# Start-up and pipeline rework: identity folded into the weight pick, unit-wise loads for the first two batches, first adapter split moved to ScalarE and VectorE, low-rank mix issued one unit later

A Trainium2 kernel in raw Bass, reviewed for correctness before it was run.

## The reference

~~~python
import numpy as np
import jax
import jax.numpy as jnp
def _softmax(x, axis=-1):
    return jax.nn.softmax(x, axis=axis)
def _gelu(x):
    return jax.nn.gelu(x, approximate=True)
def _silu(x):
    return jax.nn.silu(x)
def _sigmoid(x):
    return jax.nn.sigmoid(x)
def _layernorm(x, axis=-1, eps=1e-05):
    m = jnp.mean(x, axis=axis, keepdims=True)
    v = jnp.var(x, axis=axis, keepdims=True)
    return (x - m) / jnp.sqrt(v + eps)
def _scatter_add(tgt, idx, src, axis=0):
    return tgt.at[idx].add(src)
def _segment_sum(src, seg, n):
    return jax.ops.segment_sum(src, seg, n)
kernel_name = 'mk_cond_resid_d2_seqx_r2_7e80f1'
def setup_inputs(seed: int=0):
    np.random.seed(seed)
    _w = jnp.asarray
    def _rec_inputs():
        import jax
        import jax.numpy as jnp
        _rk = jax.random.key(seed)
        x = -7.109e-05 + 0.9999 * jax.random.normal(jax.random.fold_in(_rk, 1), (64, 128, 2048), jnp.float32)
        _lenS = 128 - jax.random.randint(jax.random.fold_in(_rk, 7), (64,), 0, max(1, 128 // 4) + 1, jnp.int32)
        _lenS2 = 128 - jax.random.randint(jax.random.fold_in(_rk, 8), (64,), 0, max(1, 128 // 4) + 1, jnp.int32)
        itok_B_0_15 = jax.random.randint(jax.random.fold_in(_rk, 11), (64,), 0, 16, jnp.int32)
        itok_B_4_50 = jax.random.randint(jax.random.fold_in(_rk, 12), (64,), 4, 51, jnp.int32)
        return (x, itok_B_0_15, itok_B_4_50)
    x, itok_B_0_15, itok_B_4_50 = _rec_inputs()
    def _L0_cond_setup():
        import jax, jax.numpy as jnp
        import numpy as np
        NUM_CONDITIONS = 16
        IN_CH = 128
        OUT_CH = 128
        B = 64
        T = 2048
        key = jax.random.key(seed)
        k_x, k_w, k_c = jax.random.split(key, 3)
        x = jax.random.normal(k_x, (B, IN_CH, T), dtype=jnp.float32)
        bound = float(np.sqrt(6.0 / IN_CH))
        weights = jax.random.uniform(k_w, (NUM_CONDITIONS, IN_CH, OUT_CH), dtype=jnp.float32, minval=-bound, maxval=bound)
        condition = jax.random.randint(k_c, (B,), 0, NUM_CONDITIONS, dtype=jnp.int64)
        return {'x': x, 'weights': weights, 'condition': condition}
    _L0_cond_all = _L0_cond_setup()
    _L0_cond_in = {k: v for k, v in _L0_cond_all.items() if k in ('weights',)}
    del _L0_cond_all
    def _L1_cond_setup():
        import jax, jax.numpy as jnp
        import numpy as np
        RANK = 16
        ALPHA = 16.0
        SCALING = ALPHA / RANK
        key = jax.random.key(seed)
        k1, k2, k3, k4 = jax.random.split(key, 4)
        batch, n_tok, d_in, d_out, n_adapters, rank = (8, 1024, 2048, 2048, 64, RANK)
        x = jax.random.normal(k1, (batch, n_tok, d_in), dtype=jnp.float32)
        A = jax.random.normal(k2, (n_adapters, d_out, rank), dtype=jnp.float32) * 0.02
        B = jax.random.normal(k3, (n_adapters, rank, d_in), dtype=jnp.float32)
        adapter_ids = jax.random.randint(k4, (batch,), 0, n_adapters, dtype=jnp.int32)
        return {'x': x, 'A': A, 'B': B, 'adapter_ids': adapter_ids}
    _L1_cond_all = _L1_cond_setup()
    _L1_cond_in = {k: v for k, v in _L1_cond_all.items() if k in ('A', 'B')}
    del _L1_cond_all
    return {'x': x, 'itok_B_0_15': itok_B_0_15, 'itok_B_4_50': itok_B_4_50, 'L0_cond_weights': _L0_cond_in['weights'], 'L1_cond_A': _L1_cond_in['A'], 'L1_cond_B': _L1_cond_in['B']}
def reference(x, itok_B_0_15, itok_B_4_50, L0_cond_weights, L1_cond_A, L1_cond_B):
    import jax
    import jax.numpy as jnp
    def _L0_cond_ref(x, weights, condition):
        import jax, jax.numpy as jnp
        import numpy as np
        NUM_CONDITIONS = 16
        IN_CH = 128
        OUT_CH = 128
        B = 64
        T = 2048
        W = weights[condition]
        return jnp.einsum('bct,bcd->bdt', x, W)
    def _L1_cond_ref(x, A, B, adapter_ids):
        import jax, jax.numpy as jnp
        import numpy as np
        RANK = 16
        ALPHA = 16.0
        SCALING = ALPHA / RANK
        B_req = B[adapter_ids]
        A_req = A[adapter_ids]
        Bx = jnp.einsum('bni,bri->bnr', x, B_req)
        out = jnp.einsum('bnr,bor->bno', Bx, A_req)
        return out * SCALING
    x = x + _L0_cond_ref(x, L0_cond_weights, itok_B_0_15)
    x = x + _L1_cond_ref(x, L1_cond_A, L1_cond_B, itok_B_4_50)
    return x
_drawn_inputs = setup_inputs
def setup_inputs(seed=0):
    import zlib
    import numpy as np
    out = dict(_drawn_inputs(seed))
    spreads = {}
    factors = {}
    for name, (base, spread) in spreads.items():
        noise = np.random.default_rng([zlib.crc32(name.encode()), seed]).standard_normal(out[name].shape)
        drawn = base * np.exp(spread * noise) if base else spread * noise
        out[name] = jnp.asarray(drawn.astype(out[name].dtype))
    for name, factor in factors.items():
        out[name] = (out[name] * factor).astype(out[name].dtype)
    return out
~~~

## The kernel before

This version passed the check below.

~~~python
from contextlib import ExitStack
import concourse.bass as bass
from concourse import mybir
F32 = mybir.dt.float32
F32R = mybir.dt.float32r
I32 = mybir.dt.int32
ALU = mybir.AluOpType
AX = mybir.AxisListType
P = 128
BATCHES, CHANNELS, TIME = 64, 128, 2048
CONDITIONS = 16
RANK = 16
HL = 2 * RANK
UNIT = 512
UNITS = TIME // UNIT
CHUNKS = UNIT // P
BLOCK = 32
STRIDE = TIME // BLOCK
BODY = 4
TURNS = BATCHES // BODY
SLOTS = BODY * UNITS
AHEAD = 2
BEHIND = UNITS
B_FOLD = TIME // 256
A_PARTS = 4
A_BLOCKS = STRIDE // A_PARTS
def live(count):
    return not (isinstance(count, int) and count <= 0)
def cond_lora_residual(nc, x, cond_ids, adapter_ids, weights, lora_a, lora_b, out):
    a_dram = lora_a.rearrange("n (p j) r -> n p (j r)", j=STRIDE)
    b_dram = lora_b.rearrange("n r (h f) -> n (r h) f", h=B_FOLD)
    with ExitStack() as ctx:
        def sbuf(name, shape, dtype=F32):
            return ctx.enter_context(nc.sbuf_tensor(name, shape, dtype))
        def psum(name):
            return ctx.enter_context(nc.psum_tensor(name, [P, UNIT], F32))
        def sem(name):
            return ctx.enter_context(nc.semaphore(name))
        ident = sbuf("ident", [P, P])
        m_all = sbuf("m_all", [P, CONDITIONS, P])
        ids = sbuf("ids", [1, 2, BATCHES], I32)
        x_in = [sbuf(f"x_in{k}", [P, TIME]) for k in range(BODY)]
        x_out = [sbuf(f"x_out{k}", [P, TIME]) for k in range(BODY)]
        a_raw = [sbuf(f"a_raw{i}", [P, STRIDE, RANK]) for i in range(2)]
        b_raw = [sbuf(f"b_raw{k}", [P, TIME // B_FOLD]) for k in range(BODY)]
        xt_hi = [sbuf(f"xt_hi{u}", [P, UNIT], F32R) for u in range(UNITS)]
        xt_lo = [sbuf(f"xt_lo{u}", [P, UNIT], F32R) for u in range(UNITS)]
        a_hl = [sbuf(f"a_hl{i}", [P, STRIDE, HL], F32R) for i in range(2)]
        at_part = [sbuf(f"at_part{i}", [P, A_BLOCKS, BLOCK]) for i in range(2)]
        at = [sbuf(f"at{i}", [P, TIME], F32R) for i in range(2)]
        bt = [sbuf(f"bt{i}", [P, UNITS * CHUNKS, HL], F32R) for i in range(2)]
        m_sel = [sbuf(f"m_sel{i}", [P, P]) for i in range(2)]
        y_t = sbuf("y_t", [P, P])
        y_rows = [sbuf(f"y_rows{i}", [P, P]) for i in range(2)]
        g = [sbuf(f"g{i}", [P, P], F32R) for i in range(2)]
        t_bank = [psum(f"t_bank{i}") for i in range(2)]
        f_bank = [psum(f"f_bank{i}") for i in range(2)]
        y_bank = [psum(f"y_bank{i}") for i in range(2)]
        small = psum("small")
        e_ps = small[:, 0:P]
        g_ps = small[:, P:2 * P]
        b_ps = psum("b_bank")[:, 0:2 * P]
        ids_in = sem("ids_in")
        w_in = sem("w_in")
        x0_loaded = [sem(f"x0_loaded{u}") for u in range(UNITS)]
        x_loaded = [sem(f"x_loaded{k}") for k in range(BODY)]
        a_loaded = [sem(f"a_loaded{i}") for i in range(2)]
        b_loaded = [sem(f"b_loaded{k}") for k in range(BODY)]
        stored = [sem(f"stored{k}") for k in range(BODY)]
        ident_zeroed = sem("ident_zeroed")
        zeroed = sem("zeroed")
        ident_made = sem("ident_made")
        consts_made = sem("consts_made")
        t_done = sem("t_done")
        hi_done = sem("hi_done")
        lo_done = sem("lo_done")
        y_done = sem("y_done")
        f_done = sem("f_done")
        evacuated = sem("evacuated")
        m_picked = sem("m_picked")
        y_copied = sem("y_copied")
        e_done = sem("e_done")
        rows_copied = sem("rows_copied")
        g_done = sem("g_done")
        g_rounded = sem("g_rounded")
        g_split = sem("g_split")
        a_rounded = sem("a_rounded")
        a_split = sem("a_split")
        b_turned = sem("b_turned")
        b_rounded = sem("b_rounded")
        b_split = sem("b_split")
        a_turned = sem("a_turned")
        at_made = sem("at_made")
        block = ctx.enter_context(nc.Block())
        @block.sync
        def _(sp):
            def load_x(q, k):
                sp.dma_start(x_in[k][:], x[BODY * q + k]).then_inc(x_loaded[k], 16)
            def load_a(k, adapter):
                for copy in range(2):
                    at_partition = 2 * BLOCK * (k % 2) + BLOCK * copy
                    sp.dma_start(a_raw[k // 2][at_partition:at_partition + BLOCK].rearrange("p j r -> p (j r)"),
                                 a_dram[adapter]).then_inc(a_loaded[k // 2], 16)
            def load_b(k, adapter):
                sp.dma_start(b_raw[k][:], b_dram[adapter]).then_inc(b_loaded[k], 16)
            def adapter_of(batch):
                return sp.value_load(ids[0:1, 1, bass.ds(batch, 1)], min_val=0,
                                     max_val=lora_a.shape[0] - 1)
            sp.dma_start(ids[0:1, 0, :], cond_ids).then_inc(ids_in, 16)
            sp.dma_start(ids[0:1, 1, :], adapter_ids).then_inc(ids_in, 16)
            for u in range(UNITS):
                sp.dma_start(x_in[0][:, UNIT * u:UNIT * (u + 1)],
                             x[0, :, UNIT * u:UNIT * (u + 1)]).then_inc(x0_loaded[u], 16)
                if u == 1:
                    sp.wait_ge(ids_in, 32)
                    adapter = adapter_of(0)
                    load_b(0, adapter)
            load_x(0, 1)
            load_a(0, adapter)
            adapter = adapter_of(1)
            load_b(1, adapter)
            load_a(1, adapter)
            sp.dma_start(m_all[:], weights.rearrange("m c d -> c m d")).then_inc(w_in, 16)
            load_x(0, 2)
            for k in (2, 3):
                adapter = adapter_of(k)
                load_b(k, adapter)
                load_a(k, adapter)
            def turn(q, last):
                for k in range(BODY):
                    b = BODY * q + k
                    if not last:
                        adapter = adapter_of(b + BODY)
                        sp.wait_ge(a_split, b + 1 if k % 2 else b + 2)
                        load_a(k, adapter)
                        sp.wait_ge(b_turned, b + 1)
                        load_b(k, adapter)
                    if not last or k == 0:
                        if live(UNITS * b):
                            sp.wait_ge(f_done, UNITS * b)
                        if k == 0:
                            load_x(q, BODY - 1)
                        else:
                            load_x(q + 1, k - 1)
                    if live(b):
                        sp.wait_ge(evacuated, UNITS * b)
                        sp.dma_start(out[b - 1], x_out[(k - 1) % BODY][:]).then_inc(stored[(k - 1) % BODY], 16)
            turn(0, False)
            with sp.Fori(1, TURNS - 1) as q:
                turn(q, False)
            turn(TURNS - 1, True)
            for u in range(UNITS):
                sp.wait_ge(evacuated, UNITS * (BATCHES - 1) + u + 1)
                sp.dma_start(out[BATCHES - 1, :, UNIT * u:UNIT * (u + 1)],
                             x_out[BODY - 1][:, UNIT * u:UNIT * (u + 1)]).then_inc(stored[BODY - 1], 16)
            for k in range(BODY):
                sp.wait_ge(stored[k], 16 * (TURNS if k < BODY - 1 else TURNS - 1 + UNITS))
        @block.gpsimd
        def _(pool):
            nc.gpsimd.memset(ident[:], 0.0).then_inc(ident_zeroed, 1)
            pool.wait_ge(ident_zeroed, 1)
            nc.gpsimd.affine_select(out=ident[:], in_=ident[:], compare_op=ALU.not_equal, fill=1.0, base=0,
                                    pattern=[[-1, P]], channel_multiplier=1).then_inc(ident_made, 1)
            def split_a(k, n):
                js = slice(STRIDE // 2 * (k % 2), STRIDE // 2 * (k % 2 + 1))
                raw, part = a_raw[k // 2][:, js, :], a_hl[k // 2][:, js, :]
                nc.gpsimd.tensor_copy(part[:, :, 0:RANK], raw).then_inc(a_rounded, 1)
                pool.wait_ge(a_rounded, n + 1)
                nc.gpsimd.tensor_tensor(part[:, :, RANK:HL], raw, part[:, :, 0:RANK], ALU.subtract).then_inc(a_split, 1)
            pool.wait_ge(a_loaded[0], 64)
            split_a(0, 0)
            split_a(1, 1)
            pool.wait_ge(ids_in, 32)
            pool.wait_ge(consts_made, 1)
            def turn(q, last):
                for k in range(BODY):
                    b = BODY * q + k
                    if live(UNITS * (b - 1)):
                        pool.wait_ge(f_done, UNITS * (b - 1))
                    ka, qa = (k + 2) % BODY, q + (k + 2) // BODY
                    more = not last or k < BODY - 2
                    if more and k % 2 == 0:
                        pool.wait_ge(a_loaded[ka // 2], 64 * (qa + 1))
                        if live(2 * b):
                            pool.wait_ge(a_turned, 2 * b)
                    cond = pool.value_load(ids[0:1, 0, bass.ds(b, 1)], min_val=0, max_val=CONDITIONS - 1)
                    nc.gpsimd.tensor_copy(m_sel[k % 2][:], m_all[:, cond, :]).then_inc(m_picked, 1)
                    if more:
                        split_a(ka, b + 2)
            turn(0, False)
            with pool.Fori(1, TURNS - 1) as q:
                turn(q, False)
            turn(TURNS - 1, True)
        @block.scalar
        def _(act):
            def round_unit(s, u):
                i = (u + AHEAD) % UNITS
                act.wait_ge(t_done, s + AHEAD + 1)
                if live(s + AHEAD + 1 - UNITS):
                    act.wait_ge(y_done, s + AHEAD + 1 - UNITS)
                nc.scalar.copy(xt_hi[i][:], t_bank[u % 2][:]).then_inc(hi_done, 1)
            def evacuate(k, u, count):
                act.wait_ge(f_done, count)
                nc.scalar.copy(x_out[k][:, UNIT * u:UNIT * (u + 1)], f_bank[u % 2][:]).then_inc(evacuated, 1)
            def place_at(k, part):
                first = A_BLOCKS * (2 * (k % 2) + part)
                to = at[k // 2][:].rearrange("m (p j) -> m j p", j=STRIDE)[:, first:first + A_BLOCKS, :]
                nc.scalar.copy(to, at_part[part][:]).then_inc(at_made, 1)
            round_unit(-2, UNITS - 2)
            round_unit(-1, UNITS - 1)
            for part in range(2):
                act.wait_ge(a_turned, part + 1)
                place_at(0, part)
            def turn(q, first, last):
                for k in range(BODY):
                    b = BODY * q + k
                    for u in range(UNITS):
                        s = SLOTS * q + UNITS * k + u
                        if not (last and UNITS * k + u + AHEAD >= SLOTS):
                            round_unit(s, u)
                        f = (UNITS * k + u - BEHIND - 1) % SLOTS
                        if not (first and UNITS * k + u < BEHIND + 1):
                            if f % UNITS == 0:
                                used = q if UNITS * k + u >= BEHIND + 1 else q - 1
                                if live(used):
                                    act.wait_ge(stored[f // UNITS], 16 * used)
                            evacuate(f // UNITS, f % UNITS, s - BEHIND)
                        if u in (2, 3) and not (last and k == BODY - 1):
                            act.wait_ge(a_turned, 2 * b + 1 + u)
                            if u == 2 and k % 2 and live(UNITS * (b - 1)):
                                act.wait_ge(f_done, UNITS * (b - 1))
                            place_at((k + 1) % BODY, u - 2)
            turn(0, True, False)
            with act.Fori(1, TURNS - 1) as q:
                turn(q, False, False)
            turn(TURNS - 1, False, True)
            for n in range(UNITS * BATCHES - BEHIND - 1, UNITS * BATCHES):
                if n % UNITS == 0:
                    act.wait_ge(stored[BODY - 1], 16 * (TURNS - 1))
                evacuate(n % SLOTS // UNITS, n % UNITS, n + 1)
        @block.vector
        def _(dve):
            def rest_of_unit(s, u):
                i = (u + AHEAD) % UNITS
                dve.wait_ge(hi_done, s + AHEAD + 1)
                nc.vector.tensor_tensor(xt_lo[i][:], t_bank[u % 2][:], xt_hi[i][:], ALU.subtract).then_inc(lo_done, 1)
            def split_b(k, b):
                part = bt[k % 2][:].rearrange("p (h f) c -> p h f c", h=B_FOLD)
                hi, lo = part[:, :, :, 0:RANK], part[:, :, :, RANK:HL]
                turned = b_ps.rearrange("p (f r h) -> p h f r", f=2, h=B_FOLD)
                dve.wait_ge(b_turned, b + 1)
                if live(UNITS * (b - 1)):
                    dve.wait_ge(y_done, UNITS * (b - 1))
                nc.vector.tensor_copy(hi, turned).then_inc(b_rounded, 1)
                dve.wait_ge(b_rounded, b + 1)
                nc.vector.tensor_tensor(lo, turned, hi, ALU.subtract).then_inc(b_split, 1)
            def turn_a(k, part):
                first = A_BLOCKS * (2 * (k % 2) + part)
                nc.vector.transpose(at_part[part][:], a_hl[k // 2][:, first:first + A_BLOCKS, :].bitcast(F32)).then_inc(a_turned, 1)
            def copy_y(k, b):
                dve.wait_ge(y_done, UNITS * b)
                nc.vector.tensor_copy(y_t[0:HL, :], y_bank[(k - 1) % 2][0:HL, 0:P]).then_inc(y_copied, 1)
            def make_rows(k, b):
                i = (k - 1) % 2
                dve.wait_ge(e_done, b)
                halves = e_ps[:, 0:HL].rearrange("c (n h r) -> c n r h", n=1, h=2).to_broadcast([P, 4, RANK, 2])
                rows = y_rows[i][:, 4 * RANK * i:4 * RANK * (i + 1)].rearrange("c (n r) -> c n r", r=RANK)
                nc.vector.tensor_reduce(rows, halves, AX.X, ALU.add).then_inc(rows_copied, 1)
            def make_g(k, b):
                i = (k - 1) % 2
                dve.wait_ge(g_done, b)
                if live(UNITS * (b - 2)):
                    dve.wait_ge(f_done, UNITS * (b - 2))
                nc.vector.tensor_copy(g[i][:], g_ps).then_inc(g_rounded, 1)
                dve.wait_ge(g_rounded, b)
                lo = slice(4 * RANK * i + HL, 4 * RANK * (i + 1))
                nc.vector.tensor_tensor(g[i][lo, :], g_ps[lo, :], g[i][lo, :], ALU.subtract).then_inc(g_split, 1)
            dve.wait_ge(ident_made, 1)
            nc.vector.memset(y_t[:], 0.0).then_inc(zeroed, 1)
            nc.vector.memset(y_rows[0][:], 0.0).then_inc(zeroed, 1)
            nc.vector.memset(y_rows[1][:], 0.0).then_inc(zeroed, 1)
            rest_of_unit(-2, UNITS - 2)
            split_b(0, 0)
            rest_of_unit(-1, UNITS - 1)
            dve.wait_ge(w_in, 16)
            nc.vector.tensor_tensor(m_all[:], m_all[:],
                                    ident[:].rearrange("p (m d) -> p m d", m=1).to_broadcast([P, CONDITIONS, P]),
                                    ALU.add).then_inc(consts_made, 1)
            dve.wait_ge(a_split, 1)
            turn_a(0, 0)
            turn_a(0, 1)
            dve.wait_ge(zeroed, 3)
            def turn(q, first, last):
                for k in range(BODY):
                    b = BODY * q + k
                    for u in range(UNITS):
                        s = SLOTS * q + UNITS * k + u
                        behind = not (first and k == 0)
                        if u == 0 and behind:
                            copy_y(k, b)
                        if not (last and UNITS * k + u + AHEAD >= SLOTS):
                            rest_of_unit(s, u)
                        if u == 0 and behind:
                            make_rows(k, b)
                            make_g(k, b)
                        if u == 0 and not (last and k == BODY - 1):
                            split_b((k + 1) % BODY, b + 1)
                        if u in (1, 2) and not (last and k == BODY - 1):
                            if u == 1:
                                dve.wait_ge(a_split, b + 2)
                            if live(2 * b + u):
                                dve.wait_ge(at_made, 2 * b + u)
                            turn_a((k + 1) % BODY, u - 1)
            turn(0, True, False)
            with dve.Fori(1, TURNS - 1) as q:
                turn(q, False, False)
            turn(TURNS - 1, False, True)
            copy_y(0, BATCHES)
            make_rows(0, BATCHES)
            make_g(0, BATCHES)
        @block.tensor
        def _(pe):
            def transpose_unit(s, position, turn_of_x):
                k, u = position // UNITS % BODY, position % UNITS
                loads = turn_of_x + 1 - (k == 0)
                if not live(loads):
                    pe.wait_ge(x0_loaded[u], 16)
                elif u == 0:
                    pe.wait_ge(x_loaded[k], 16 * loads)
                if live(s + AHEAD - 1):
                    pe.wait_ge(lo_done, s + AHEAD - 1)
                for c in range(CHUNKS):
                    col = UNIT * u + P * c
                    last = nc.tensor.transpose(t_bank[u % 2][:, P * c:P * (c + 1)], x_in[k][:, col:col + P], ident[:])
                last.then_inc(t_done, 1)
            def y_unit(k, u, s, b):
                pe.wait_ge(lo_done, s + 1)
                if u == 0:
                    pe.wait_ge(b_split, b + 1)
                for c in range(CHUNKS):
                    for half in (xt_hi, xt_lo):
                        last = nc.tensor.matmul(y_bank[k % 2][0:HL, 0:P], bt[k % 2][:, CHUNKS * u + c, :],
                                                half[u][:, P * c:P * (c + 1)],
                                                start=(u == 0 and c == 0 and half is xt_hi),
                                                stop=(u == UNITS - 1 and c == CHUNKS - 1 and half is xt_lo))
                last.then_inc(y_done, 1)
            def sum_halves(k, b):
                pe.wait_ge(y_copied, b)
                nc.tensor.transpose(e_ps, y_t[:], ident[:]).then_inc(e_done, 1)
            def mix_low_rank(k, b):
                pe.wait_ge(rows_copied, b)
                nc.tensor.matmul(g_ps, y_rows[(k - 1) % 2][:], m_sel[(k - 1) % 2][:],
                                 start=True, stop=True).then_inc(g_done, 1)
            def mix_unit(k, u, s, b):
                if live(s - BEHIND - 1):
                    pe.wait_ge(evacuated, s - BEHIND - 1)
                if u == 0:
                    pe.wait_ge(m_picked, b)
                nc.tensor.matmul(f_bank[u % 2][:], m_sel[(k - 1) % 2][:],
                                 x_in[(k - 1) % BODY][:, UNIT * u:UNIT * (u + 1)], start=True, stop=False)
            def add_low_rank(k, u, b):
                if u == 0:
                    pe.wait_ge(g_split, b)
                    if k % 2:
                        pe.wait_ge(at_made, 2 * b + 2)
                nc.tensor.matmul(f_bank[u % 2][:], g[(k - 1) % 2][:],
                                 at[(k - 1) % BODY // 2][:, UNIT * u:UNIT * (u + 1)],
                                 start=False, stop=True).then_inc(f_done, 1)
            def turn_b(k, b):
                for f in range(2):
                    last = nc.tensor.transpose(b_ps[:, P * f:P * (f + 1)], b_raw[k][:, P * f:P * (f + 1)], ident[:])
                last.then_inc(b_turned, 1)
            pe.wait_ge(ident_made, 1)
            transpose_unit(-2, 0, 0)
            transpose_unit(-1, 1, 0)
            pe.wait_ge(b_loaded[0], 16)
            turn_b(0, 0)
            pe.wait_ge(zeroed, 3)
            def turn(q, first, last):
                for k in range(BODY):
                    b = BODY * q + k
                    for u in range(UNITS):
                        s = SLOTS * q + UNITS * k + u
                        position = UNITS * k + u + AHEAD
                        behind = not (first and k == 0)
                        if not (last and position >= SLOTS):
                            transpose_unit(s, position, q + position // SLOTS)
                        if behind:
                            mix_unit(k, u, s, b)
                        if u == 1 and behind:
                            add_low_rank(k, 0, b)
                        if u == 0 and behind:
                            sum_halves(k, b)
                        if u > 0 and behind:
                            add_low_rank(k, u, b)
                        y_unit(k, u, s, b)
                        if u == 0 and not (last and k == BODY - 1):
                            kb, qb = (k + 1) % BODY, q + (k + 1) // BODY
                            pe.wait_ge(b_loaded[kb], 16 * (qb + 1))
                            turn_b(kb, b + 1)
                        if u == 0 and behind:
                            mix_low_rank(k, b)
            turn(0, True, False)
            with pe.Fori(1, TURNS - 1) as q:
                turn(q, False, False)
            turn(TURNS - 1, False, True)
            mix_unit(0, 0, UNITS * BATCHES, BATCHES)
            sum_halves(0, BATCHES)
            mix_unit(0, 1, UNITS * BATCHES + 1, BATCHES)
            mix_low_rank(0, BATCHES)
            add_low_rank(0, 0, BATCHES)
            add_low_rank(0, 1, BATCHES)
            for u in range(2, UNITS):
                mix_unit(0, u, UNITS * BATCHES + u, BATCHES)
                add_low_rank(0, u, BATCHES)
_INS = ['x', 'itok_B_0_15', 'itok_B_4_50', 'L0_cond_weights', 'L1_cond_A', 'L1_cond_B']
def kernel(**inputs):
    import numpy as np
    import concourse.bacc as bacc
    from concourse.bass_utils import run_bass_kernel_spmd
    nc = bacc.Bacc("TRN2", target_bir_lowering=False, num_devices=1)
    arrays, args = {}, []
    for name in _INS:
        a = np.ascontiguousarray(inputs[name])
        if name.startswith("itok"):
            a = a.reshape(1, -1)
        arrays[f"in_{name}"] = a
        args.append(nc.dram_tensor(f"in_{name}", a.shape, mybir.dt.from_np(a.dtype), kind="ExternalInput").ap())
    out = nc.dram_tensor("out", (BATCHES, CHANNELS, TIME), F32, kind="ExternalOutput").ap()
    cond_lora_residual(nc, *args, out)
    result = run_bass_kernel_spmd(nc, [arrays], core_ids=[0])
    return result.results[0]["out"]
~~~

## The change

The change shortens the prologue and takes waiting out of the steady loop. The residual identity is no longer added to all sixteen weight matrices up front; GpSimd adds it while picking each batch's matrix. Batches 0 and 1 arrive in 512-column pieces with one semaphore each, and the first adapter pair is rounded on ScalarE and split on VectorE so that GpSimd is not on the start-up path. The low-rank matmul and its evacuation move to unit 1, so that TensorE does not stall on VectorE at the end of unit 0.

~~~diff
--- before.py
+++ after.py
@@ -36,9 +36,9 @@
             return ctx.enter_context(nc.psum_tensor(name, [P, UNIT], F32))
         def sem(name):
             return ctx.enter_context(nc.semaphore(name))
         ident = sbuf("ident", [P, P])
-        m_all = sbuf("m_all", [P, CONDITIONS, P])
+        w_all = sbuf("w_all", [P, CONDITIONS, P])
         ids = sbuf("ids", [1, 2, BATCHES], I32)
         x_in = [sbuf(f"x_in{k}", [P, TIME]) for k in range(BODY)]
         x_out = [sbuf(f"x_out{k}", [P, TIME]) for k in range(BODY)]
         a_raw = [sbuf(f"a_raw{i}", [P, STRIDE, RANK]) for i in range(2)]
@@ -61,17 +61,16 @@
         g_ps = small[:, P:2 * P]
         b_ps = psum("b_bank")[:, 0:2 * P]
         ids_in = sem("ids_in")
         w_in = sem("w_in")
-        x0_loaded = [sem(f"x0_loaded{u}") for u in range(UNITS)]
+        first_loaded = [sem(f"first_loaded{n}") for n in range(2 * UNITS)]
         x_loaded = [sem(f"x_loaded{k}") for k in range(BODY)]
         a_loaded = [sem(f"a_loaded{i}") for i in range(2)]
         b_loaded = [sem(f"b_loaded{k}") for k in range(BODY)]
         stored = [sem(f"stored{k}") for k in range(BODY)]
         ident_zeroed = sem("ident_zeroed")
         zeroed = sem("zeroed")
         ident_made = sem("ident_made")
-        consts_made = sem("consts_made")
         t_done = sem("t_done")
         hi_done = sem("hi_done")
         lo_done = sem("lo_done")
         y_done = sem("y_done")
@@ -90,8 +89,11 @@
         b_rounded = sem("b_rounded")
         b_split = sem("b_split")
         a_turned = sem("a_turned")
         at_made = sem("at_made")
+        def a_half(k):
+            js = slice(STRIDE // 2 * (k % 2), STRIDE // 2 * (k % 2 + 1))
+            return a_raw[k // 2][:, js, :], a_hl[k // 2][:, js, 0:RANK], a_hl[k // 2][:, js, RANK:HL]
         block = ctx.enter_context(nc.Block())
         @block.sync
         def _(sp):
             def load_x(q, k):
@@ -105,23 +107,29 @@
                 sp.dma_start(b_raw[k][:], b_dram[adapter]).then_inc(b_loaded[k], 16)
             def adapter_of(batch):
                 return sp.value_load(ids[0:1, 1, bass.ds(batch, 1)], min_val=0,
                                      max_val=lora_a.shape[0] - 1)
+            def load_first(n):
+                b, cols = n // UNITS, slice(n % UNITS * UNIT, (n % UNITS + 1) * UNIT)
+                sp.dma_start(x_in[b][:, cols], x[b, :, cols]).then_inc(first_loaded[n], 16)
+            load_first(0)
             sp.dma_start(ids[0:1, 0, :], cond_ids).then_inc(ids_in, 16)
             sp.dma_start(ids[0:1, 1, :], adapter_ids).then_inc(ids_in, 16)
-            for u in range(UNITS):
-                sp.dma_start(x_in[0][:, UNIT * u:UNIT * (u + 1)],
-                             x[0, :, UNIT * u:UNIT * (u + 1)]).then_inc(x0_loaded[u], 16)
-                if u == 1:
-                    sp.wait_ge(ids_in, 32)
-                    adapter = adapter_of(0)
-                    load_b(0, adapter)
-            load_x(0, 1)
+            load_first(1)
+            sp.wait_ge(ids_in, 32)
+            adapter = adapter_of(0)
+            load_b(0, adapter)
+            load_first(2)
+            load_first(3)
+            load_first(4)
             load_a(0, adapter)
             adapter = adapter_of(1)
+            load_a(1, adapter)
             load_b(1, adapter)
-            load_a(1, adapter)
-            sp.dma_start(m_all[:], weights.rearrange("m c d -> c m d")).then_inc(w_in, 16)
+            load_first(5)
+            sp.dma_start(w_all[:], weights.rearrange("m c d -> c m d")).then_inc(w_in, 16)
+            load_first(6)
+            load_first(7)
             load_x(0, 2)
             for k in (2, 3):
                 adapter = adapter_of(k)
                 load_b(k, adapter)
@@ -161,18 +169,14 @@
             pool.wait_ge(ident_zeroed, 1)
             nc.gpsimd.affine_select(out=ident[:], in_=ident[:], compare_op=ALU.not_equal, fill=1.0, base=0,
                                     pattern=[[-1, P]], channel_multiplier=1).then_inc(ident_made, 1)
             def split_a(k, n):
-                js = slice(STRIDE // 2 * (k % 2), STRIDE // 2 * (k % 2 + 1))
-                raw, part = a_raw[k // 2][:, js, :], a_hl[k // 2][:, js, :]
-                nc.gpsimd.tensor_copy(part[:, :, 0:RANK], raw).then_inc(a_rounded, 1)
+                raw, hi, lo = a_half(k)
+                nc.gpsimd.tensor_copy(hi, raw).then_inc(a_rounded, 1)
                 pool.wait_ge(a_rounded, n + 1)
-                nc.gpsimd.tensor_tensor(part[:, :, RANK:HL], raw, part[:, :, 0:RANK], ALU.subtract).then_inc(a_split, 1)
-            pool.wait_ge(a_loaded[0], 64)
-            split_a(0, 0)
-            split_a(1, 1)
+                nc.gpsimd.tensor_tensor(lo, raw, hi, ALU.subtract).then_inc(a_split, 1)
             pool.wait_ge(ids_in, 32)
-            pool.wait_ge(consts_made, 1)
+            pool.wait_ge(w_in, 16)
             def turn(q, last):
                 for k in range(BODY):
                     b = BODY * q + k
                     if live(UNITS * (b - 1)):
@@ -183,9 +187,9 @@
                         pool.wait_ge(a_loaded[ka // 2], 64 * (qa + 1))
                         if live(2 * b):
                             pool.wait_ge(a_turned, 2 * b)
                     cond = pool.value_load(ids[0:1, 0, bass.ds(b, 1)], min_val=0, max_val=CONDITIONS - 1)
-                    nc.gpsimd.tensor_copy(m_sel[k % 2][:], m_all[:, cond, :]).then_inc(m_picked, 1)
+                    nc.gpsimd.tensor_tensor(m_sel[k % 2][:], w_all[:, cond, :], ident[:], ALU.add).then_inc(m_picked, 1)
                     if more:
                         split_a(ka, b + 2)
             turn(0, False)
             with pool.Fori(1, TURNS - 1) as q:
@@ -207,8 +211,12 @@
                 to = at[k // 2][:].rearrange("m (p j) -> m j p", j=STRIDE)[:, first:first + A_BLOCKS, :]
                 nc.scalar.copy(to, at_part[part][:]).then_inc(at_made, 1)
             round_unit(-2, UNITS - 2)
             round_unit(-1, UNITS - 1)
+            act.wait_ge(a_loaded[0], 64)
+            for h in range(2):
+                raw, hi, _ = a_half(h)
+                nc.scalar.copy(hi, raw).then_inc(a_rounded, 1)
             for part in range(2):
                 act.wait_ge(a_turned, part + 1)
                 place_at(0, part)
             def turn(q, first, last):
@@ -281,12 +289,12 @@
             nc.vector.memset(y_rows[1][:], 0.0).then_inc(zeroed, 1)
             rest_of_unit(-2, UNITS - 2)
             split_b(0, 0)
             rest_of_unit(-1, UNITS - 1)
-            dve.wait_ge(w_in, 16)
-            nc.vector.tensor_tensor(m_all[:], m_all[:],
-                                    ident[:].rearrange("p (m d) -> p m d", m=1).to_broadcast([P, CONDITIONS, P]),
-                                    ALU.add).then_inc(consts_made, 1)
+            for h in range(2):
+                dve.wait_ge(a_rounded, h + 1)
+                raw, hi, lo = a_half(h)
+                nc.vector.tensor_tensor(lo, raw, hi, ALU.subtract).then_inc(a_split, 1)
             dve.wait_ge(a_split, 1)
             turn_a(0, 0)
             turn_a(0, 1)
             dve.wait_ge(zeroed, 3)
@@ -297,13 +305,14 @@
                         s = SLOTS * q + UNITS * k + u
                         behind = not (first and k == 0)
                         if u == 0 and behind:
                             copy_y(k, b)
+                        if u == 1 and behind:
+                            make_g(k, b)
                         if not (last and UNITS * k + u + AHEAD >= SLOTS):
                             rest_of_unit(s, u)
                         if u == 0 and behind:
                             make_rows(k, b)
-                            make_g(k, b)
                         if u == 0 and not (last and k == BODY - 1):
                             split_b((k + 1) % BODY, b + 1)
                         if u in (1, 2) and not (last and k == BODY - 1):
                             if u == 1:
@@ -321,11 +330,11 @@
         @block.tensor
         def _(pe):
             def transpose_unit(s, position, turn_of_x):
                 k, u = position // UNITS % BODY, position % UNITS
-                loads = turn_of_x + 1 - (k == 0)
+                loads = turn_of_x + 1 - (k < 2)
                 if not live(loads):
-                    pe.wait_ge(x0_loaded[u], 16)
+                    pe.wait_ge(first_loaded[UNITS * k + u], 16)
                 elif u == 0:
                     pe.wait_ge(x_loaded[k], 16 * loads)
                 if live(s + AHEAD - 1):
                     pe.wait_ge(lo_done, s + AHEAD - 1)
@@ -384,8 +393,10 @@
                         position = UNITS * k + u + AHEAD
                         behind = not (first and k == 0)
                         if not (last and position >= SLOTS):
                             transpose_unit(s, position, q + position // SLOTS)
+                        if u == 1 and behind:
+                            mix_low_rank(k, b)
                         if behind:
                             mix_unit(k, u, s, b)
                         if u == 1 and behind:
                             add_low_rank(k, 0, b)
@@ -397,10 +408,8 @@
                         if u == 0 and not (last and k == BODY - 1):
                             kb, qb = (k + 1) % BODY, q + (k + 1) // BODY
                             pe.wait_ge(b_loaded[kb], 16 * (qb + 1))
                             turn_b(kb, b + 1)
-                        if u == 0 and behind:
-                            mix_low_rank(k, b)
             turn(0, True, False)
             with pe.Fori(1, TURNS - 1) as q:
                 turn(q, False, False)
             turn(TURNS - 1, False, True)
~~~

## The check

The check is the build for the chip, then a run in the instruction-level simulator with its race detector on. The run must end, and the outputs must be finite and agree with the reference within bounds. The ways it can end:

A. it passes
B. a data race: two accesses to the same memory (SBUF, PSUM or DRAM) that nothing orders, a PSUM bank conflict among them
C. a semaphore race: a wait that different increments can meet, or an increment or clear that is not ordered with a wait and can change what the wait sees
D. deadlock or hang: instructions wait on each other for ever, whether the build finds the cycle, the simulator stops, or the run times out
E. NaN or inf turns up in an output or on the way
F. wrong values: finite, but they differ from the reference by more than the check allows
G. a read of memory that was never written or still holds another tile's data, or an access out of bounds
H. the build refuses the kernel: no space, an operand or instruction that the hardware rules do not allow, or a check of the builder such as low-precision accumulation
I. the chip stops the program with an error

## The review, before the run

**1. `ident` on GpSimd.** GpSimd writes `ident` with `affine_select(...).then_inc(ident_made, 1)`. The new pick reads it on the same engine: `nc.gpsimd.tensor_tensor(m_sel[k % 2][:], w_all[:, cond, :], ident[:], ALU.add)`.
- Before the first pick (b=0) GpSimd waits for `ids_in` 32, `w_in` 16 and `a_loaded[1]` 64. The `f_done` and `a_turned` waits are not live at b=0.
- All three are DMA completions issued by `sp`, which never waits on `ident_made`. GpSimd does not wait on it either.
- The old code ran two `split_a` calls first. Their `pool.wait_ge(a_rounded, n + 1)` proved later GpSimd work complete. The old pick did not read `ident` anyway.
- The kernel guards other same-engine write-then-reads with a semaphore: `ident_zeroed`, `a_rounded`, `b_rounded`, `g_rounded`. The Trainium skill's GPSIMD Engine Reference says that completion does not hold back the next Pool instruction. The stale read it measured crosses cores, and this one stays within each core's partitions, but a happens-before checker still sees an unordered write and read.

**2. `a_rounded` and `a_split` now have two producers.** ScalarE raises `a_rounded` twice in its prologue. GpSimd raises it in `split_a(2, 2)` at b=0.
- Nothing orders GpSimd's increment after ScalarE's: `a_loaded[1]` comes from DMAs that wait for neither ScalarE nor VectorE.
- VectorE's `dve.wait_ge(a_rounded, h + 1)` for 1 and 2 can therefore be met by ScalarE #1 plus GpSimd #1, with the second half not yet rounded.
- GpSimd's own wait for 3 is sound, since it needs all three increments.
- `a_split` has the same fault. GpSimd's first increment needs both ScalarE copies but neither VectorE subtract. It can help satisfy `dve.wait_ge(a_split, 1)`, VectorE's wait for 2 before `turn_a(1, 0)`, or `sp`'s wait for 2 before `load_a(0, ...)` overwrites `a_raw[0]`.
- In likely timing ScalarE and VectorE finish first, so values would come out right. The order is not proved.

**3. Which shows first.** On GpSimd's b=0 trip the pick comes before the `split_a` copy that raises `a_rounded`. A checker that follows execution meets the `ident` read first. One that resolves semaphores beforehand would report item 2 first.

**Checked and found safe**
- `first_loaded`: n = 0..7 each receive 16. `loads = turn_of_x + 1 - (k < 2)` gives 0 for batches 0 and 1. For turn 1, k=1 it asks for `x_loaded[1]` ≥ 16, which the `sp` turn's `load_x(1, 1)` supplies.
- `x_in` reuse: the `f_done` wait of 4b before reloading is unchanged.
- `mix_low_rank` at u=1: `m_picked` b was waited for by `mix_unit(k, 0)`, and `rows_copied` b orders the `g_ps` write after VectorE's read of `e_ps` in the same bank.
- `make_g` at u=1: it waits `g_done` b. `add_low_rank(k, 0)` waits `g_split` b before the next batch's `sum_halves` rewrites that bank.
- Deadlock: TensorE's u=1 transpose needs `lo_done` 4b+2, already supplied by `rest_of_unit(4b-1)`. `split_b` needs `turn_b` from u=0. `make_g` then needs only `mix_low_rank`, and no cycle appears.
- `f_bank`: `mix_unit` at slot s waits `evacuated` s-5, which is exactly the older user of that bank.
- `m_sel` reuse: `f_done` 4(b-1) covers batch b-2.
- `a_hl[0]` reuse at b=2: `a_turned` 4 covers both first halves.
- Numerics: W+I is the same fp32 add made later, and the A high/low split is the same arithmetic on other engines.
- Space: `w_all` has the size of `m_all`. The semaphore count stays below the 256 on the core, of which some are reserved.

Least trust: GpSimd's first trip, where the unguarded `ident` read is followed at once by the shared-counter increment.

A 0.06, B 0.48, C 0.41, D 0.01, E 0.01, F 0.01, G 0.01, H 0.01, I 0.00

Forecast: B

## The result

The version failed with a data race.

~~~text
RaceCondition: Single-core race (core 0)
READ(ident) without proper synchronization with prior op WRITE(ident) which is Pool instruction #7, but this READ is only synchronized with Pool instructions through #5.
Prior Instruction I-419 :  PL TensorScalarAffineSelect out=[dt.float32@ident_set:[[128, 128], [1, 128]]] in=[R[Pool_val_1065353216_420], dt.float32@ident_set:[[128, 128], [1, 128]]] base=0 pattern=[[-1, 128]] channel_multiplier=1 compare_op=AluOpType.not_equal fill_value=nan  update:S[ident_made]++1
Current Instruction I-434 :  PL TensorTensor out=[dt.float32@m_sel0_set:[[128, 128], [1, 128]]] in=[dt.float32@w_all_set:R[Pool_tmp_439][[2048, 128], [1, 128]], dt.float32@ident_set:[[128, 128], [1, 128]]] op=AluOpType.add  update:S[m_picked]++1
~~~

## The repair

A later version passed the same check. Against the failing version:

~~~diff
--- before.py
+++ after.py
@@ -76,6 +76,10 @@
         y_done = sem("y_done")
         f_done = sem("f_done")
         evacuated = sem("evacuated")
+        first_a_rounded = sem("first_a_rounded")
+        first_a_split = sem("first_a_split")
+        a_rounded = sem("a_rounded")
+        a_split = sem("a_split")
         m_picked = sem("m_picked")
         y_copied = sem("y_copied")
         e_done = sem("e_done")
@@ -83,8 +87,6 @@
         g_done = sem("g_done")
         g_rounded = sem("g_rounded")
         g_split = sem("g_split")
-        a_rounded = sem("a_rounded")
-        a_split = sem("a_split")
         b_turned = sem("b_turned")
         b_rounded = sem("b_rounded")
         b_split = sem("b_split")
@@ -139,7 +141,10 @@
                     b = BODY * q + k
                     if not last:
                         adapter = adapter_of(b + BODY)
-                        sp.wait_ge(a_split, b + 1 if k % 2 else b + 2)
+                        if not live(b):
+                            sp.wait_ge(first_a_split, 2)
+                        elif k % 2 == 0:
+                            sp.wait_ge(a_split, b)
                         load_a(k, adapter)
                         sp.wait_ge(b_turned, b + 1)
                         load_b(k, adapter)
@@ -172,10 +177,11 @@
             def split_a(k, n):
                 raw, hi, lo = a_half(k)
                 nc.gpsimd.tensor_copy(hi, raw).then_inc(a_rounded, 1)
-                pool.wait_ge(a_rounded, n + 1)
+                pool.wait_ge(a_rounded, n - 1)
                 nc.gpsimd.tensor_tensor(lo, raw, hi, ALU.subtract).then_inc(a_split, 1)
             pool.wait_ge(ids_in, 32)
             pool.wait_ge(w_in, 16)
+            pool.wait_ge(ident_made, 1)
             def turn(q, last):
                 for k in range(BODY):
                     b = BODY * q + k
@@ -215,7 +221,7 @@
             act.wait_ge(a_loaded[0], 64)
             for h in range(2):
                 raw, hi, _ = a_half(h)
-                nc.scalar.copy(hi, raw).then_inc(a_rounded, 1)
+                nc.scalar.copy(hi, raw).then_inc(first_a_rounded, 1)
             for part in range(2):
                 act.wait_ge(a_turned, part + 1)
                 place_at(0, part)
@@ -291,10 +297,10 @@
             split_b(0, 0)
             rest_of_unit(-1, UNITS - 1)
             for h in range(2):
-                dve.wait_ge(a_rounded, h + 1)
+                dve.wait_ge(first_a_rounded, h + 1)
                 raw, hi, lo = a_half(h)
-                nc.vector.tensor_tensor(lo, raw, hi, ALU.subtract).then_inc(a_split, 1)
-            dve.wait_ge(a_split, 1)
+                nc.vector.tensor_tensor(lo, raw, hi, ALU.subtract).then_inc(first_a_split, 1)
+            dve.wait_ge(first_a_split, 2)
             turn_a(0, 0)
             turn_a(0, 1)
             dve.wait_ge(zeroed, 3)
@@ -315,8 +321,8 @@
                         if u == 0 and not (last and k == BODY - 1):
                             split_b((k + 1) % BODY, b + 1)
                         if u in (1, 2) and not (last and k == BODY - 1):
-                            if u == 1:
-                                dve.wait_ge(a_split, b + 2)
+                            if u == 1 and live(b):
+                                dve.wait_ge(a_split, b)
                             if live(2 * b + u):
                                 dve.wait_ge(at_made, 2 * b + u)
                             turn_a((k + 1) % BODY, u - 1)
~~~

## Which parts matter

Each of these was run through the same check:

- only the part of the repair at lines 79 to 79 (from `m_picked = sem("m_picked")`) of the failing version: was refused by the build ("AssertionError: semaphore name "a_rounded" already allocated /   line 443, in kernel: cond_lora_residual(nc, *args, out) /   line 90, in cond_lora_residual: a_rounded = sem("a_rounded")")
- only the part of the repair at lines 179 to 179 (from `def turn(q, last):`) of the failing version: failed with a semaphore race ("SemaphoreRace: Pool (I-442) increments semaphore 140:a_rounded from 2 to 3 and is not ordered after DVE (I-1129)'s wait for it >= 1, which can be met by Activation (I-726) (incremented it to 1) and also by this update: on hardware the wait may pass after either.")
- the repair without its part at lines 86 to 87 (from `a_rounded = sem("a_rounded")`) of the failing version: was refused by the build ("AssertionError: semaphore name "a_rounded" already allocated /   line 447, in kernel: cond_lora_residual(nc, *args, out) /   line 90, in cond_lora_residual: a_rounded = sem("a_rounded")")
- the repair without its part at lines 142 to 175 (from `sp.wait_ge(a_split, b + 1 if k % 2 else b + 2)`) of the failing version: deadlocked ("DeadlockException: Deadlock detected! / simulate(): machine quiescent with 15 timeline(s) still parked — deadlock: /   core 0 I-1170: parked on SemWait { wait: SyncWait { sync_type: semaphore, id: 136, ant_name: Some("a_split"), wait_mode: sem_ge_imm, wait_value: Some(1), wait_reg: None }, receive_overhead_ns: 11 }")
- the repair without its part at lines 218 to 218 (from `nc.scalar.copy(hi, raw).then_inc(a_rounded, 1)`) of the failing version: failed with a semaphore race ("SemaphoreRace: Pool (I-440) waits for semaphore $135 a_rounded >= 1, which can be met by Activation (I-718) (incremented it to 1) and also by Pool (I-438) (incremented it to 3): on hardware the wait may pass after either.")
- the repair without its part at lines 294 to 319 (from `dve.wait_ge(a_rounded, h + 1)`) of the failing version: failed with a data race ("RaceCondition: Single-core race (core 0) / READ(a_hl0) without proper synchronization with prior op WRITE(a_hl0) which is Activation instruction #3, but this READ is only synchronized with Activation instructions through #2. / Prior Instruction I-718 : ACT TensorCopy wait:S[a_loaded0]>=64 out=[dt.float32r@a_hl0_set:[[2048, 128], [32, 32], [1, 16]]] in=[dt.float32@a_raw0_set:[[1024, 128], [1, 512]]]  update:S[first_a_rounded]++1")

## Why

**The fault.** GpSimd builds `ident` with `affine_select(...).then_inc(ident_made, 1)`. The change makes GpSimd a reader of the finished `ident` as well: `nc.gpsimd.tensor_tensor(m_sel[k % 2][:], w_all[:, cond, :], ident[:], ALU.add)`. No wait on GpSimd before the first pick covers the write.

Before the first pick, GpSimd waits for `ident_zeroed`, which proves only the memset. It then waits for `ids_in` 32, `w_in` 16 and `a_loaded[1]` 64. The last three are completions of DMAs that the sync engine issues without waiting for `ident_made`. The `f_done` and `a_turned` waits are not live at b = 0.

The message says the same: the prior write is Pool instruction #7, and the read is covered only through #5. The output `m_sel0` means k is 0 or 2. At k = 2, b is at least 2 and `pool.wait_ge(f_done, UNITS * (b - 1))` is live. That count comes from TensorE, which waits for `ident_made` before anything else. The first uncovered read is therefore the pick of batch 0.

The earlier version had an edge here. GpSimd waited for `consts_made`, which VectorE raised after `dve.wait_ge(ident_made, 1)`. Its prologue `split_a` calls also waited on later GpSimd work. The change removed both and added the read.

**What cures it.** One line of the repair does: `pool.wait_ge(ident_made, 1)` before the turns. Run alone, it takes the data race away, and the check goes on to a different fault. It is a true cure, because the wait is met by the completion of the very instruction that writes `ident`.

**The second fault, behind the first.** With only that line, the check reports a semaphore race on `a_rounded`. ScalarE raises it to 1 and 2, and GpSimd raises it from 2 to 3. Nothing orders the GpSimd increment after VectorE's wait for 1, so either engine could meet that wait.

The rest of the repair removes this by giving the first adapter pair its own semaphores, `first_a_rounded` and `first_a_split`. Each semaphore then has one producer. None of these lines bears on the reported message. They must go together:

- Leaving ScalarE on `a_rounded` gives a semaphore race again, now at GpSimd's wait for 1.
- Leaving VectorE's hunk out gives a data race on `a_hl0`. VectorE then waits on `a_rounded`, which no longer counts ScalarE's writes.
- Leaving the old counts in the sync and GpSimd waits gives a deadlock. In `split_a(2, 2)` GpSimd raises `a_rounded` to 1, then waits for 3; its next raise stands after that wait, and no other engine raises it. VectorE's wait for `a_split` 1 at b = 1 depends on the GpSimd subtract behind the same wait.

The two runs that leave `a_rounded` declared twice were refused for a duplicate name and say nothing about the fault.

**Not settled.** No run shows whether `a_split` on its own would have been reported. No run shows the values the failing version would have produced.

## On a chip

For the `ident` read itself, harm on a chip is doubtful. The Trainium skill's GPSIMD Engine Reference reports stale reads where a Pool instruction reads partitions that a different core wrote, while here each core reads only partitions it wrote, and the pick also waits behind several DMAs; no page promises that same-core case and no chip run is shown. The semaphore race behind it is a hardware hazard by the tool's own words, "on hardware the wait may pass after either".

## The review in hindsight

The forecast was right, and the deciding step was listing every wait GpSimd passes between the `affine_select` and its first pick: "All three are DMA completions issued by `sp`, which never waits on `ident_made`. GpSimd does not wait on it either." That list left the `affine_select` uncovered, as the message says.

The review also named the second fault, two producers on `a_rounded`. It leaned towards the data race showing first, without being sure of the checker, by noting that on the b=0 trip "the pick comes before the `split_a` copy that raises `a_rounded`". The result and the run with only the `ident_made` wait together bear out both points.

One explanation was incomplete. The review credits the old version's ordering to the prologue `split_a` calls. It does not mention the removed `pool.wait_ge(consts_made, 1)`, which carried VectorE's `ident_made` wait over to GpSimd. That removed line was the shortest pointer to the fault.

"In likely timing ScalarE and VectorE finish first, so values would come out right" is an estimate. The message "from 2 to 3" shows ScalarE's two increments before GpSimd's in the simulator, but no run shows what values came out.

## What to carry to other kernels

When an operation moves to another engine, list what its new operands need and find a wait on that engine for each writer, the engine's own earlier instructions included. A removed wait may have carried a second ordering through another engine, so trace what it implied before dropping it. When a counting semaphore gains a second producer engine, check that every wait on it needs all the increments of both producers, or that the second producer's increments are ordered after the first producer's increments or after every wait the first producer was meant to satisfy, or give each producer its own semaphore and recount every wait together.
